# A change to a kernel

A Trainium2 kernel in raw Bass. Each change is traced through the code before it is run; then its result is given, and at the end why.

## The inputs

From the reference program:

~~~python
kernel_name = 'mk_macaron_d1_jaxref_r8_43d6f5'
~~~

The reference program's inputs, by name, type and shape:

~~~text
L0_attn_x: float32 [4, 1024, 256]
L0_attn_w_q: float32 [256, 256]
L0_attn_w_k: float32 [256, 256]
L0_attn_w_v: float32 [256, 256]
L0_attn_w_o: float32 [256, 256]
L0_attn_gate: float32 [1]
L0_attn_memories: float32 [4, 256, 256]
L0_attn_memory_norms: float32 [4, 256]
L0_ffn_w_gate: float32 [1024, 256]
L0_ffn_w_up: float32 [1024, 256]
L0_ffn_w_down: float32 [256, 1024]
~~~

## The kernel

This version passes the check below. Parts that the changes do not touch are left out, as marked.

~~~python
from contextlib import ExitStack
import concourse.bass as bass
from concourse import mybir
F32 = mybir.dt.float32
F32R = mybir.dt.float32r
BF16 = mybir.dt.bfloat16
ALU = mybir.AluOpType
ACT = mybir.ActivationFunctionType
AX = mybir.AxisListType
P = 128
B, S, D, F = 4, 1024, 256, 1024
HEADS, HD, MEM = 16, 16, 4
TOK = B * S
TILES = TOK // P
CT = 4
CW = CT * P
CHUNKS = TILES // CT
DK = D // P
FK = F // P
LN_EPS, MEM_EPS = 1e-5, 1e-6
SCALE = float(HD) ** -0.5
GROUPS, GH = 4, 4
BT = S // P
PARTS = 6 * HD
ROWS = PARTS + 3
VW = 2 * HD
MASKED = -1.0e30
UP = 4
UW = F // UP
# ... lines 30 to 33 left out
class Tally:
    def __init__(self, sem, credit=0, step=1):
        self.sem, self.credit, self.step = sem, credit, step
    def after(self, i):
        return (i + (self.credit + 1)) * self.step
    def give(self, eng):
        if self.credit:
            eng.sem_inc(self.sem, self.credit * self.step)
def quads():
    out = []
    for qc, kbs in enumerate(((0, 1, 2, 3), (4, 0, 5, 1, 6, 2, 7, 3))):
        for kb in kbs:
            q0 = max(qc * CW, kb * P)
            out.append((qc, kb, (qc + 1) * CW - q0, kb >= qc * CT))
    return out
QUADS = quads()
NQ = len(QUADS)
FIRST_QUAD, LAST_QUAD = (0, CT), (CT - 1, NQ - 1)
DIAG = [sum(q[3] for q in QUADS[:i]) for i in range(NQ)]
NDIAG = sum(q[3] for q in QUADS)
def score_units():
    out = []
    for qt in range(BT):
        out.append((qt, 0, GH, qt, 1, 3))
        four, two, one = qt // 4 * 4, qt % 4 // 2 * 2, qt % 2
        out += [(qt, h, 1, 0, 4, 0) for h in range(GH) if four]
        out += [(qt, h, 2, four, 2, 1) for h in range(0, GH, 2) if two]
        out += [(qt, 0, GH, four + two, 1, 2)] * one
    return out
UNITS = score_units()
NU = len(UNITS)
NU0 = sum(u[0] < CT for u in UNITS)
MX = CT * GH
SLOTS = 4
def after_groups(b, g, k):
    return (b + 1, g + k - GROUPS) if g + k >= GROUPS else (b, g + k)
RING = 3
# ... lines 71 to 77 stand in the diff
    walk2 = []
    for i in range(1, NQ + next1):
        walk2 += [("scores2", i, 0), ("scores2", i, 1), ("pv", i - 1)]
        if i == MAX0 and next1:
            walk2.append(("maxrows", 1, 0))
    walk2 += [("pv", NQ - 1)] * (not next1)
    if not next1:
        for phase, quad in enumerate(BEGIN):
            walk2.insert(walk2.index(("scores2", quad, 0)) if quad < NQ else -1, ("begin", phase))
    width = sum(w for _, _, w, _ in QUADS)
    out, units, dealt, walked = [], 0, 0, 0
    all1 = len(walk1) * CW
# ... lines 90 to 92 left out
    while walk2 or units < len(walk1):
        ready = ring[-RING]
        if walk2:
# ... lines 96 to 98 left out
            elif step[0] == "pv":
                ready = max(probs[step[1]], o_free if step[1] in FIRST_QUAD else 0)
            elif step[0] == "begin":
                ready = t
            elif units < RING:
# ... lines 104 to 106 left out
        if units < len(walk1) and not early and (not walk2 or ring[-RING] <= t or ready > ring[-RING]):
            ahead, u = walk1[units]
            t = max(t, ring[-RING]) + CW * PE_COL + (PE_DIAG if UNITS[u][5] == 3 else 0)
# ... lines 110 to 112 left out
            units, dealt = units + 1, dealt + CW
# ... lines 114 to 119 left out
        if step[0] == "scores2":
            _, _, w, diag = QUADS[step[1] % NQ]
# ... lines 122 to 128 left out
        elif step[0] == "pv":
            t += 4 * QUADS[step[1]][2] * PE_COL + 60
            if step[1] in LAST_QUAD:
                act = max(act, t + HOP) + CW * ACT_COL + ACT_STEP
                o_free = act + HOP
        elif step[0] == "begin":
            t += 1000
        else:
            t += P * PE_COL
            dve = max(dve, t + 500) + 200
            ring.append(dve + HOP)
# ... lines 140 to 146 stand in the diff
    out = []
    for steps in groups:
        out.append([])
        for step, *a in steps:
            ringed = step in RING_STEPS
            out[-1].append((step, a, n if ringed else None))
            n += ringed
    return out
def turns(last):
    return numbered([timeline(not last or g + 1 < GROUPS, not last or g + 2 < GROUPS) for g in range(GROUPS)], 0)
def count(turn_list):
    return sum(n is not None for steps in turn_list for _, _, n in steps)
# ... lines 159 to 168 left out
def build(nc, x, wg, wu, wd, wq, wk, wv, wo, memT, norms, gate, out):
    ctx = ExitStack()
    with ctx:
        def sem(name):
            return ctx.enter_context(nc.semaphore(name))
        def sb(name, shape, dt=F32, where=ctx):
            return where.enter_context(nc.sbuf_tensor(name, shape, dt))
        def pair(name, shape, where=ctx):
            return sb(name + "_h", shape, F32R, where), sb(name + "_l", shape, F32R, where)
        def first(n):
            return isinstance(n, int) and n == 0
        def is_last(c):
            return isinstance(c, int) and c == CHUNKS - 1
        q_parts = nc.dram_tensor("q_parts", [3, D, TOK], BF16, kind="Internal").ap()
# ... lines 183 to 188 stand in the diff
        wds = pair("wd", [P, FK, D])
        wos = pair("wo", [P, DK, D])
        ident = sb("ident", [P, P])
        ident_b = sb("ident_b", [P, P], BF16)
        ones_b = sb("ones_b", [P, GH * S // P], BF16)
        mean_w = sb("mean_w", [P, P])
        xT = pair("xT", [P, DK, CW])
        xn = sb("xn", [P, CT, D])
        ln_sb = {tag: (sb("stats" + tag, [P, CT, 6]), sb("mv" + tag, [P, CT, 2]),
                       sb("veps" + tag, [P, CT]), sb("rstd" + tag, [P, CT])) for tag in ("_f", "_p")}
        neg_half = sb("neg_half", [P, CT])
        gate_sb = sb("gate_sb", [P, 1])
        gate_e = sb("gate_e", [P, 1])
# ... lines 202 to 211 stand in the diff
            with ExitStack() as r:
                wqkvo_raw = sb("wqkvo_raw", [P, 4, DK, D], F32, r)
                memT_raw = sb("memT_raw", [P, MEM, DK, D], F32, r)
                wd_raw = sb("wd_raw", [P, FK, D], F32, r)
                with ExitStack() as r2:
                    wg_raw, wu_raw = sb("wg_raw", [P, DK, F], F32, r2), sb("wu_raw", [P, DK, F], F32, r2)
                memTs = pair("memTs", [P, MEM, DK, D], r)
            sig = pair("sig", [P, DK, S], att)
            xTp = pair("xTp", [P, DK, CW], att)
            elu = sb("elu", [P, DK, CW], F32, att)
            rest = sb("rest", [P, 2, CW], F32, att)
            part = [sb(f"part_{n}", [P, 2, CW], BF16, att) for n in "hml"]
            va = sb("va", [P, VA, HEADS, VW], F32, att)
            nrm = pair("nrm", [P, DK, MEM], att)
# ... lines 226 to 237 left out
            wmem = sb("wmem", [P, MEM], F32, att)
            coef = sb("coef", [P, BT, MEM], F32, att)
            silu = sb("silu", [P, 2, CW], F32, att)
            gT = pair("gT", [P, FK, CW], att)
        with ExitStack() as r:
            Q, K, Vg = ([None] * GROUPS for _ in range(3))
            def slot(g):
                Q[g] = sb(f"Q{g}", [P, 2, GH, CW], BF16, r)
                K[g] = sb(f"K{g}", [P, GH, S], BF16, r)
                Vg[g] = sb(f"Vg{g}", [P, BT, GH * VW], F32, r)
# ... lines 248 to 253 stand in the diff
            mask = sb("mask", [P, GH, P], BF16, r)
            part_mx = sb("part_mx", [P, 2, 2 * MX, SLOTS], F32, r)
            rmx = sb("rmx", [P, 2, 2 * MX], F32, r)
            mx_rest = sb("mx_rest", [CT * GH, 2, P], F32, r)
            mx_part = [sb(f"mx_{n}", [CT * GH, 2, P], BF16, r) for n in "hml"]
        big = [ctx.enter_context(nc.psum_tensor(f"big{i}", [P, 2 * CW], F32)) for i in range(2)]
        bank = [ctx.enter_context(nc.psum_tensor(f"bank{i}", [P, CW], F32)) for i in range(4)]
        def half(i):
            return big[i // 2][:, (i % 2) * CW:(i % 2 + 1) * CW]
        x0_in, x1_in, xr_in = sem("x0_in"), sem("x1_in"), sem("xr_in")
        w_in = {n: sem(f"{n}_in") for n in ("wd", "wqkvo", "memT", "small")}
        up_in = {n: [sem(f"{n}{i}_in") for i in range(UP)] for n in ("wg", "wu")}
        consts, ident_ok, mask_ok = sem("consts"), sem("ident_ok"), sem("mask_ok")
# ... lines 267 to 277 left out
        class Ffn:
            def __init__(self, tag):
                self.second = tag == "2"
                self.g_ready, self.u_ready = Tally(sem("g_ready" + tag)), Tally(sem("u_ready" + tag))
                self.silu_done = Tally(sem("silu_done" + tag), 2)
                self.mul_done = Tally(sem("mul_done" + tag), 2)
                self.hi_done = Tally(sem("hi_done" + tag))
                self.lo_done = Tally(sem("lo_done" + tag), 2)
                self.gated = gated2 if self.second else silu
                self.d_ready = Tally(sem("d_ready" + tag), 1)
# ... lines 288 to 294 stand in the diff
                return c * (2 * CT) + (CT if is_last(c) else 2 * CT)
            def proj_at(self, c):
                return 0 if first(c) else c * (2 * CT) - CT
        ffn1, ffn2 = Ffn("1"), Ffn("2")
        sp_hi, sp_lo, mwo_ready = sem("sp_hi"), sem("sp_lo"), Tally(sem("mwo_ready"))
        mwo_hi, mwo_lo = sem("mwo_hi"), Tally(sem("mwo_lo"), 2)
        gate_step = sem("gate_step")
        va_ones = sem("va_ones")
        qk_ready = Tally(sem("qk_ready"))
        ph_done, rest_done = Tally(sem("ph_done")), Tally(sem("rest_done"), 4)
        pm_done, pl_done = Tally(sem("pm_done")), Tally(sem("pl_done"), 4)
        part_out = [Tally(sem(f"part_out{o}"), 1, 48) for o in range(2)]
        min_done, qe_done = Tally(sem("min_done")), Tally(sem("qe_done"))
        sf_done, sh_done, sl_done = Tally(sem("sf_done"), 2), Tally(sem("sh_done")), Tally(sem("sl_done"), 2)
        v_ready, v_free = Tally(sem("v_ready")), Tally(sem("v_free"))
        va_out = [Tally(sem(f"va_out{t}"), 1, 16) for t in range(CT)]
        raw_ready, raw_step = Tally(sem("raw_ready")), sem("raw_step")
        rawT_done, raw_turned = Tally(sem("rawT_done")), Tally(sem("raw_turned"))
        rel_ready, rexp_done, rmax_done = Tally(sem("rel_ready")), Tally(sem("rexp_done")), Tally(sem("rmax_done"))
        am_ready, am_done = Tally(sem("am_ready")), Tally(sem("am_done"), 2)
        am_step = sem("am_step")
        stack_in = [Tally(sem(f"stack_in{g}"), 0, 16 * 19) for g in range(GROUPS)]
        k_ones = [sem(f"k_ones{g}") for g in range(GROUPS)]
        ones_ok, ones_out = sem("ones_ok"), sem("ones_out")
        s_ready, ring_free = Tally(sem("s_ready")), Tally(sem("ring_free"))
        slots_ok, mx_done = sem("slots_ok"), Tally(sem("mx_done"))
        st_ready, p_done = Tally(sem("st_ready")), Tally(sem("p_done"), 2)
        masked, pv_done = Tally(sem("masked")), Tally(sem("pv_done"), 2)
        mT_ready = Tally(sem("mT_ready"), 1)
        mh_done = Tally(sem("mh_done"))
        mm_done, ml_done = Tally(sem("mm_done")), Tally(sem("ml_done"))
        mrow_in = [Tally(sem(f"mrow_in{i}"), 1, 16 * 3) for i in range(2)]
        o_out = Tally(sem("o_out"), 1)
        O_out = [Tally(sem(f"O_out{qc}"), 1, 16) for qc in range(2)]
        def apart(eng):
            eng.nop(nofuse=True)
        def dve_stats(dve, ln, n, chunk):
# ... lines 332 to 335 left out
            for t in range(CT):
                dve.bn_stats(ln.stats[:, t, :], X[:, chunk * CT + t, :]).then_inc(ln.st_done, 1)
# ... lines 338 to 351 left out
        def dve_norm(dve, ln, n, chunk):
# ... lines 353 to 355 left out
            for t in range(CT):
                dve.tensor_scalar(xn[:, t, :], X[:, chunk * CT + t, :], ln.mv[:, t, 0:1], ln.rstd[:, t:t + 1],
                                  ALU.subtract, ALU.mult).then_inc(ln.xn_done, 1)
        def pe_xT(pe, ln, n, at):
# ... lines 360 to 362 left out
            for k in range(DK):
                for t in range(CT):
                    last = pe.transpose(at[k][:, t * P:(t + 1) * P], xn[:, t, k * P:(k + 1) * P], ident[:, :])
                last.then_inc(ln.xTr_done, 1)
# ... lines 367 to 375 left out
        def products(pe, dst, w, x_, wi, xi, nk):
            n = 0
            for k in range(nk):
                for a, b in ((0, 0), (0, 1), (1, 0)):
                    last = pe.matmul(dst, wi(w[a], k), xi(x_[b], k), start=n == 0, stop=n == 3 * nk - 1)
                    n += 1
            return last
# ... lines 383 to 392 left out
        def pe_down(pe, f, c, t, dst):
            for j in range(FK):
                if t == 0:
                    pe.wait_ge(f.lo_done.sem, f.lo_done.after(c * FK + j))
                for n, (a, b) in enumerate(((0, 0), (0, 1), (1, 0))):
                    last = pe.matmul(dst, gT[a][:, j, t * P:(t + 1) * P], wds[b][:, j, :],
                                     start=j == 0 and n == 0, stop=j == FK - 1 and n == 2)
            last.then_inc(f.d_ready.sem, 1)
# ... lines 401 to 405 left out
        def pe_proj(pe, f, c):
            for t in range(CT):
# ... lines 408 to 410 left out
                products(pe, dst, oT, wos, lambda a, k: a[:, k, t * P:(t + 1) * P],
# ... lines 412 to 435 left out
                    act_hi(act, f, c, j - 1)
                if n_next is not None and j == 4:
                    act_proj(act, f, c + 1)
            act_hi(act, f, c, FK - 1)
            if n_next is not None:
                act_xT(act, ln_f, n_next, bank)
        def act_proj(act, f, c):
            for k in range(DK):
                act.wait_ge(f.o_div.sem, f.o_div.after(c * DK + k))
                act.activation(oT[0][:, k, :], o_in[:, 0, k, :], ACT.Copy).then_inc(f.oh.sem, 1)
# ... lines 446 to 456 stand in the diff
                dve.tensor_tensor(oT[1][:, k, :], o_in[:, 0, k, :], oT[0][:, k, :].bitcast(F32),
                                  ALU.subtract).then_inc(f.ol.sem, 1)
        def dve_residual(dve, f, chunk, i0, scale):
            for t in range(CT):
                dve.wait_ge(f.d_ready.sem, f.d_ready.after(i0 + t))
                dve.scalar_tensor_tensor(X[:, chunk * CT + t, :], proj_bank(chunk, t)[:, 0:D], scale,
                                         X[:, chunk * CT + t, :], ALU.mult, ALU.add).then_inc(f.x_done.sem, 1)
        def dve_mul(dve, f, c, j):
            i = c * FK + j
            dve.wait_ge(f.silu_done.sem, f.silu_done.after(i))
            dve.wait_ge(f.u_ready.sem, f.u_ready.after(i))
            dve.wait_ge(f.lo_done.sem, f.lo_done.after(i - 2))
            dve.tensor_tensor(f.gated[:, j % 2, :], silu[:, j % 2, :], half(2 + j % 2),
                              ALU.mult).then_inc(f.mul_done.sem, 1)
        def dve_ffn(dve, f, c, n_next, next_chunk):
            for j in range(FK):
# ... lines 473 to 478 stand in the diff
                dve_residual(dve, f, next_chunk, f.proj_at(c + 1), 1.0)
                dve.wait_ge(f.x_done.sem, f.x_done.after(f.proj_at(c + 1) + (CT - 1)))
                dve_stats(dve, ln_f, n_next, next_chunk)
                dve_down(dve, f, c, (0, 1))
                dve_norm(dve, ln_f, n_next, next_chunk)
                dve_down(dve, f, c, (2,))
                dve_xT(dve, ln_f, n_next, bank)
                dve_down(dve, f, c, (3,))
            else:
                dve_down(dve, f, c, range(CT))
        def dve_down(dve, f, c, ts):
            for t in ts:
                i = f.down_at(c) + t
                dve.wait_ge(f.d_ready.sem, f.d_ready.after(i))
                dve.scalar_tensor_tensor(X[:, c * CT + t, :], bank[2 + t % 2][:, 0:D], 0.5,
                                         X[:, c * CT + t, :], ALU.mult, ALU.add).then_inc(f.x_done.sem, 1)
# ... lines 495 to 522 left out
            if b == B - 2:
                return tail_bank[0:2] if t == CT else tail_bank[2:4]
            return tail_bank[2 * (t % 2):2 * (t % 2) + 2]
        def down_bank(t):
            return main_bank[3 - t % 2][:, 0:D]
        ring_at = [bank[0], bank[1], bank[3]]
        def ring_done(b, n):
            return ring_free.after(b * PER_BATCH + (n + len(START)))
        def max_rows(eng, b, g, i):
            G = b * GROUPS + g
            for s, done in enumerate((mh_done, mm_done, ml_done)):
# ... lines 534 to 539 stand in the diff
            x_v = x.rearrange("(n p) d -> p n d", p=P)
            out_v = out.rearrange("(n p) d -> p n d", p=P)
            sp.dma_start(X[:, 0:CT, :], x_v[:, 0:CT, :]).then_inc(x0_in, 16)
            for i in range(UP):
                cols = slice(i * UW, (i + 1) * UW)
                sp.dma_start(wg_raw[:, :, cols], wg[:, :, cols]).then_inc(up_in["wg"][i], 16)
                sp.dma_start(wu_raw[:, :, cols], wu[:, :, cols]).then_inc(up_in["wu"][i], 16)
            sp.dma_start(wd_raw[:, :, :], wd).then_inc(w_in["wd"], 16)
            sp.dma_start(X[:, CT:2 * CT, :], x_v[:, CT:2 * CT, :]).then_inc(x1_in, 16)
            sp.dma_start(nrm_raw[:, :, :], norms).then_inc(w_in["small"], 16)
            sp.wait_ge(ones_ok, 1)
            for r in range(ROWS - PARTS):
                sp.dma_start(ones_dram[r, :].rearrange("(p n) -> p n", p=P), ones_b[:, :]).then_inc(ones_out, 16)
            sp.dma_start(gate_sb[:, :], gate.partition_broadcast(P)).then_inc(w_in["small"], 16)
# ... lines 554 to 556 left out
            for c in range(2, CHUNKS):
                sp.dma_start(X[:, c * CT:(c + 1) * CT, :], x_v[:, c * CT:(c + 1) * CT, :]).then_inc(xr_in, 16)
            for t in part_out + va_out:
                t.give(sp)
            def project_chunk(k):
                b, cc = k // 2, k % 2
                def parts(o, which=(0, 1, 2)):
                    dst = q_parts if o < DK else k_parts
                    for s in which:
                        done = (ph_done, pm_done, pl_done)[s]
                        sp.wait_ge(done.sem, done.after(k * 4 + o))
                        sp.dma_start(dst[s, (o % DK) * P:(o % DK + 1) * P, b * S + cc * CW:b * S + (cc + 1) * CW],
                                     part[s][:, o % 2, :]).then_inc(part_out[o % 2].sem, 16)
                def values(ts):
                    for t in ts:
                        sp.wait_ge(v_free.sem, v_free.after(k * CT + t))
                        sp.dma_start(v_dram[b, :, :, cc * CT + t, :].rearrange("g p e -> p g e"),
                                     va[:, t % VA, :, :].rearrange("p (g h) e -> p g (h e)", g=GROUPS)
# ... lines 575 to 591 left out
            def load(b, g):
                done = stack_in[g].sem
                def rows_of(parts, s, t0, n):
                    v = parts[s, g * GH * HD:(g + 1) * GH * HD, bass.ds(b * S + t0, n)]
                    return v.rearrange("(h d) t -> d h t", h=GH)
                for i in range(6):
                    rows = slice(i * HD, (i + 1) * HD)
                    for qc in range(2):
                        sp.dma_start(Q[g][rows, qc, :, :], rows_of(q_parts, Q_ROWS[i], qc * CW, CW)).then_inc(done, 16)
                    sp.dma_start(K[g][rows, :, :], rows_of(k_parts, K_ROWS[i], 0, S)).then_inc(done, 16)
# ... lines 602 to 613 left out
            for t in part_out:
                sp.wait_ge(t.sem, t.after(2 * CHUNKS - 1))
            for t in va_out:
                sp.wait_ge(t.sem, t.after(CHUNKS - 1))
            sp.wait_ge(sl_done.sem, sl_done.after(DK * CHUNKS - 1))
            sp.wait_ge(raw_turned.sem, raw_turned.after(CHUNKS - 1))
            load(0, 1)
            ones_rows(1)
            mrow_in[0].give(sp)
            mrow_in[1].give(sp)
# ... lines 624 to 635 stand in the diff
                    "h r e q -> (h r e) q"), Osb[:, qc, :]).then_inc(O_out[qc].sem, 16)
            def core_turn(b, last=False):
                plan = turns(last)
                for g in range(GROUPS):
                    G = b * GROUPS + g
                    if G:
                        store_o(G - 1, 1)
                    if not (last and g > 0):
                        if not first(G):
                            sp.wait_ge(pv_done.sem, pv_done.after(G * NQ - 1))
# ... lines 646 to 659 stand in the diff
            ones_rows(3)
            for b in range(B):
                core_turn(b, b == B - 1)
# ... lines 663 to 682 stand in the diff
            pool.memset(neg_half[:, :], -0.5).then_inc(consts, 1)
            pool.memset(ident[:, :], 0.0).then_inc(ident_ok, 1)
            pool.memset(mean_w[:, :], 1.0 / S).then_inc(consts, 1)
            pool.memset(ones_b[:, :], 1.0).then_inc(ones_ok, 1)
            pool.wait_ge(ident_ok, 1)
            pool.affine_select(out=ident[:, :], in_=ident[:, :], compare_op=ALU.not_equal, fill=1.0, base=0,
                               pattern=[[-1, P]], channel_multiplier=1).then_inc(consts, 1)
            pool.wait_ge(consts, 3)
            pool.tensor_copy(ident_b[:, :], ident[:, :]).then_inc(consts, 1)
            pool_rstd(pool, ln_f, 0)
            for t in (ffn1.lo_done, ffn2.lo_done, pl_done, sl_done):
                t.give(pool)
            def part_lo(k, o):
# ... lines 696 to 698 left out
                pool.tensor_tensor(part[2][:, o % 2, :], rest[:, o % 2, :], part[1][:, o % 2, :],
                                   ALU.subtract).then_inc(pl_done.sem, 1)
            def sig_lo(k, o):
                cols = slice(k % 2 * CW, (k % 2 + 1) * CW)
                pool.wait_ge(sh_done.sem, sh_done.after(k * DK + o))
                pool.tensor_tensor(sig[1][:, o, cols], elu[:, o, :], sig[0][:, o, cols].bitcast(F32),
                                   ALU.subtract).then_inc(sl_done.sem, 1)
            for c in range(CHUNKS):
# ... lines 707 to 709 left out
                for j in range(FK):
                    pool_lo(pool, ffn1, c, j)
                    if k == 0 and j == 4:
                        pool.wait_ge(mwo_ready.sem, mwo_ready.after(DK * MEM - 1))
                        pool.memset(va[:, :, :, HD:VW], 1.0).then_inc(va_ones, 1)
# ... lines 715 to 729 left out
            pool.affine_select(out=mask[:, :, :], in_=mask[:, :, :], compare_op=ALU.is_ge, fill=MASKED, base=0,
                               pattern=[[0, GH], [-1, P]], channel_multiplier=1).then_inc(mask_ok, 1)
# ... lines 732 to 738 left out
            def core_maxrows(b, g, i, done):
                m = 2 * (b * GROUPS + g) + i
                pool.wait_ge(ring_free.sem, done)
                pool.wait_ge(mrow_in[i].sem, mrow_in[i].after(b * GROUPS + (g - 1)))
# ... lines 743 to 747 left out
            def causal(G, i, pair):
                if QUADS[i % NQ][3]:
                    pool.wait_ge(p_done.sem, p_done.after((G * NQ + i) * 2 + pair))
                    h0 = (i % 2) * GH + 2 * pair
# ... lines 752 to 755 left out
            def core_turn(b, last=False):
                plan = turns(last)
                for g in range(GROUPS):
                    G = b * GROUPS + g
                    for step, a, n in plan[g]:
                        if step == "scores2":
                            causal(G, *a)
                        elif step == "maxrows":
                            core_maxrows(*after_groups(b, g, a[0]), a[1], ring_done(b, n))
                        elif step == "begin" and a[0] == 2:
                            pool_rstd(pool, ln_f, CHUNKS)
            for step, a, n in START:
                if step == "maxrows":
                    core_maxrows(0, *a, ring_done(0, n))
            causal(0, 0, 0)
# ... lines 771 to 777 stand in the diff
        def _(act):
            for t in (ffn1.silu_done, ffn2.silu_done):
                t.give(act)
            act.preload_act_table(ACT.Silu)
            def up_part(i):
                cols = slice(i * UW, (i + 1) * UW)
                for n, dst, src in (("wg", wgs, wg_raw), ("wu", wus, wu_raw)):
                    act.wait_ge(up_in[n][i], 16)
                    act.activation(dst[0][:, :, cols], src[:, :, cols], ACT.Copy).then_inc(up_hi, 1)
            def weights(j):
                if j < UP - 1:
                    up_part(j + 1)
                if j == 3:
                    act.wait_ge(w_in["wd"], 16)
                    for i in range(2):
                        rows = slice(i * FK // 2, (i + 1) * FK // 2)
                        act.activation(wds[0][:, rows, :], wd_raw[:, rows, :], ACT.Copy).then_inc(wd_hi, 1)
# ... lines 795 to 810 left out
            def high(k, o):
                act.wait_ge(qk_ready.sem, qk_ready.after(k * 4 + o))
                act.wait_ge(part_out[o % 2].sem, part_out[o % 2].after(k * 2 + o // 2 - 1))
                act.activation(part[0][:, o % 2, :], qk_bank(k, o), ACT.Copy).then_inc(ph_done.sem, 1)
            def middle(k, o):
                act.wait_ge(rest_done.sem, rest_done.after(k * 4 + o))
                act.activation(part[1][:, o % 2, :], rest[:, o % 2, :], ACT.Copy).then_inc(pm_done.sem, 1)
# ... lines 818 to 820 left out
            def sig_hi(k, o):
# ... lines 822 to 824 left out
                act.activation(sig[0][:, o, k % 2 * CW:(k % 2 + 1) * CW], elu[:, o, :],
# ... lines 826 to 840 left out
            def values(k, ts):
                for t in ts:
# ... lines 843 to 849 left out
                    act.activation(va[:, t % VA, :, 0:HD], v_bank(k, t).rearrange("p (h e) -> p h e", h=HEADS),
# ... lines 851 to 861 left out
            for c in range(CHUNKS):
                k = c - 1
                for j in range(FK):
# ... lines 865 to 871 left out
                    if k >= 0:
                        if j == 3:
                            act_xT(act, ln_p, k, xT_bank(k))
                        elif j == 4:
                            queries(k)
                        elif j == 5:
                            values(k, (0, 1))
                        elif j == 6:
# ... lines 880 to 882 left out
                        elif j == 7:
# ... lines 884 to 902 left out
            def exps(G, i, pair):
                w = QUADS[i % NQ][2]
                if pair == 0:
                    act.wait_ge(pv_done.sem, pv_done.after(G * NQ + i - 2))
                act.wait_ge(st_ready.sem, st_ready.after((G * NQ + i) * 2 + pair))
                st = big[pair][:, :].rearrange("p (h q) -> p h q", h=2)
                h0 = (i % 2) * GH + 2 * pair
                act.activation(PT[:, h0:h0 + 2, 0:w], st[:, :, 0:w], ACT.Exp, scale=SCALE).then_inc(p_done.sem, 1)
            def core_turn(b, last=False):
                plan = turns(last)
                for g in range(GROUPS):
                    G = b * GROUPS + g
                    for step, a, n in plan[g]:
                        if step == "scores2":
                            exps(G, *a)
                        elif step == "begin" and a[0] == 0:
                            act_proj(act, ffn2, 0)
                        elif step == "begin" and a[0] == 2:
                            act_xT(act, ln_f, CHUNKS, bank)
                        elif step == "pv" and a[0] in LAST_QUAD:
                            qc = LAST_QUAD.index(a[0])
                            act.wait_ge(pv_done.sem, pv_done.after(G * NQ + a[0]))
                            act.wait_ge(O_out[qc].sem, O_out[qc].after(G - 1))
                            act.activation(Osb[:, qc, :], bank[2][:, :], ACT.Copy).then_inc(o_out.sem, 1)
            max_rows(act, 0, 0, 0)
            max_rows(act, 0, 0, 1)
            act.wait_ge(am_done.sem, am_done.after(2 * B * BT - 1))
            exps(0, 0, 0)
            exps(0, 0, 1)
# ... lines 932 to 938 stand in the diff
        def _(dve):
            for f in (ffn1, ffn2):
                f.mul_done.give(dve)
                f.x_done.give(dve)
            def up_part(i):
                cols = slice(i * UW, (i + 1) * UW)
                for n, (w, raw) in enumerate(((wgs, wg_raw), (wus, wu_raw))):
                    dve.wait_ge(up_hi, 2 * i + n + 1)
                    dve.tensor_tensor(w[1][:, :, cols], raw[:, :, cols], w[0][:, :, cols].bitcast(F32),
                                      ALU.subtract).then_inc(up_lo, 1)
            def weights(j):
                if j < UP - 1:
                    up_part(j + 1)
                if j == 3:
                    for i in range(2):
                        rows = slice(i * FK // 2, (i + 1) * FK // 2)
                        dve.wait_ge(wd_hi, i + 1)
                        dve.tensor_tensor(wds[1][:, rows, :], wd_raw[:, rows, :], wds[0][:, rows, :].bitcast(F32),
# ... lines 957 to 973 left out
            def memories_wo(j):
                for i in (2 * j, 2 * j + 1):
                    dve.wait_ge(mwo_hi, i + 1)
                    at = (slice(None), i // MEM, slice((i % MEM) * D, (i % MEM + 1) * D))
                    dve.tensor_tensor(mwo[1][at], main_bank[i % 2][:, 0:D], mwo[0][at].bitcast(F32),
                                      ALU.subtract).then_inc(mwo_lo.sem, 1)
            def gates():
# ... lines 981 to 983 left out
                dve.reciprocal(g_mem[:, :], gate_d[:, :]).then_inc(gate_step, 1)
# ... lines 985 to 989 left out
            def residual_stats(c, t):
                dve.wait_ge(ffn1.d_ready.sem, ffn1.d_ready.after(c * CT + t))
                tile = X[:, c * CT + t, :]
# ... lines 993 to 1004 left out
            def low(k, o):
                dve.wait_ge(ph_done.sem, ph_done.after(k * 4 + o))
                dve.wait_ge(pl_done.sem, pl_done.after(k * 4 + (o - 2)))
                dve.tensor_tensor(rest[:, o % 2, :], qk_bank(k, o), part[0][:, o % 2, :],
# ... lines 1009 to 1025 left out
            def raw_clip(k):
# ... lines 1027 to 1031 left out
                if k % 2:
                    dve.wait_ge(raw_step, at + 4)
                    dve.reciprocal(rinv[:, :, :], rawc[:, :, :]).then_inc(raw_step, 1)
# ... lines 1035 to 1042 left out
            def relevance(b):
# ... lines 1044 to 1046 left out
                dve.tensor_reduce(rmax[:, :], rel[:, :], AX.X, ALU.max, negate=True).then_inc(rmax_done.sem, 1)
            def memory_weights(b):
                dve.wait_ge(rexp_done.sem, rexp_done.after(b))
                dve.reciprocal(rnorm[:, :], rsum[:, :]).then_inc(raw_step, 1)
# ... lines 1051 to 1057 left out
            def memory_add(b, t):
                at = mem_bank(b, t)
                for m in range(MEM):
                    if m % 2 == 0:
                        dve.wait_ge(am_ready.sem, am_ready.after((b * BT + t) * 2 + m // 2))
                    tile = X[:, b * BT + t, :]
                    last = dve.scalar_tensor_tensor(tile, at[m // 2][:, m % 2 * D:(m % 2 + 1) * D],
                                                    coef[:, t, m:m + 1], tile, ALU.mult, ALU.add)
                    if m % 2:
                        last.then_inc(am_done.sem, 1)
                        if m < MEM - 1:
                            dve.wait_ge(am_done.sem, am_done.after((b * BT + t) * 2))
                    else:
                        last.then_inc(am_step, 1)
# ... lines 1072 to 1117 left out
            def row_max(b, g, u, n, done):
                G = b * GROUPS + g
# ... lines 1120 to 1123 left out
                dve.tensor_reduce(part_mx[:, g % 2, col:col + (nh - 1) * CT + 1:CT, slot], s, AX.X,
                                  ALU.max).then_inc(ring_free.sem, 1)
                if u in (NU0 - 1, NU - 1):
# ... lines 1127 to 1130 left out
                    cols = slice(i * MX, (i + 1) * MX)
                    dve.tensor_reduce(rmx[:, g % 2, cols], part_mx[:, g % 2, cols, :], AX.X,
                                      ALU.max).then_inc(mx_done.sem, 1)
            def core_maxrows(b, g, i, n):
                m = 2 * (b * GROUPS + g) + i
                s = ring_at[ring_bank(n)][0:MX, 0:P]
                dve.wait_ge(mrow_in[i].sem, mrow_in[i].after(b * GROUPS + (g - 1)))
                dve.wait_ge(mT_ready.sem, mT_ready.after(m))
                apart(dve)
                dve.tensor_scalar(mx_part[0][:, i, :], s, -1.0, None, ALU.mult).then_inc(mh_done.sem, 1)
                dve.wait_ge(mh_done.sem, mh_done.after(m))
                dve.scalar_tensor_tensor(mx_rest[:, i, :], s, -1.0, mx_part[0][:, i, :], ALU.mult,
                                         ALU.subtract).then_inc(ring_free.sem, 1)
# ... lines 1144 to 1149 stand in the diff
                        elif step == "maxrows":
                            core_maxrows(*after_groups(b, g, a[0]), a[1], n)
                        elif step == "begin":
                            if a[0] == 0:
                                dve_proj_div(dve, ffn2, 0)
                                dve_proj_lo(dve, ffn2, 0)
                            elif a[0] == 1:
                                dve_residual(dve, ffn2, 0, 0, 1.0)
                                dve.wait_ge(ffn2.x_done.sem, ffn2.x_done.after(CT - 1))
                                dve_stats(dve, ln_f, CHUNKS, 0)
# ... lines 1160 to 1180 left out
            low(LAST, 3)
            start(START[EARLY:3 * EARLY])
            raw_sums(LAST)
            raw_clip(LAST)
            relevance(B - 1)
            start(START[3 * EARLY:4 * EARLY])
            memory_weights(B - 1)
            for t in range(BT):
                memory_add(B - 1, t)
                start(START[(4 + t) * EARLY:(5 + t) * EARLY])
# ... lines 1191 to 1197 stand in the diff
        def _(pe):
            pe.wait_ge(consts, 4)
            for f in (ffn1, ffn2):
                f.d_ready.give(pe)
            def weights(j):
                if j % (FK // UP) == 0:
                    pe.wait_ge(up_lo, 2 * (j // (FK // UP)) + 2)
            def memories_wo(j):
                pe.wait_ge(sp_lo, 2)
                for i in (2 * j, 2 * j + 1):
# ... lines 1208 to 1230 left out
            def norms_T(k):
                pe.wait_ge(rest_done.sem, rest_done.after(k * 4 + 2))
                pe.wait_ge(sl_done.sem, sl_done.after(k * DK + 1))
                products(pe, raw_bank(k)[0:MEM, :], nrm, sig, lambda a, kk: a[:, kk, :],
                         lambda a, kk: a[:, kk, k % 2 * CW:(k % 2 + 1) * CW], DK).then_inc(raw_ready.sem, 1)
# ... lines 1236 to 1246 left out
            def memory_tile(b, t):
                at = mem_bank(b, t)
                for hf in range(2):
                    products(pe, at[hf], sig, mwo, lambda a, k: a[:, k, t * P:(t + 1) * P],
                             lambda a, k: a[:, k, hf * CW:(hf + 1) * CW], DK).then_inc(am_ready.sem, 1)
# ... lines 1252 to 1254 left out
            for c in range(CHUNKS):
# ... lines 1256 to 1258 left out
                for j in range(FK):
# ... lines 1260 to 1268 left out
                    if c >= 3:
                        if j == 0:
                            memory_tile(mb, m0)
                        elif j == 1:
                            memory_tile(mb, m0 + 1)
                        elif j == 2:
                            added(mb, m0)
                            memory_tile(mb, m0 + 2)
                        elif j == 3:
# ... lines 1278 to 1305 left out
                for t in range(CT):
                    if t >= 2:
                        pe.wait_ge(ffn1.x_done.sem, ffn1.x_done.after(c * CT + t - 2))
                    elif k >= 0:
# ... lines 1310 to 1318 left out
            def tail(start):
# ... lines 1320 to 1343 left out
                for t in range(BT):
                    if t == 1:
                        pe.wait_ge(raw_step, B * RAW - 3)
                    elif t > 1:
# ... lines 1348 to 1350 left out
            pv_done.give(pe)
# ... lines 1352 to 1356 left out
            def scores1(b, g, u, s):
# ... lines 1358 to 1364 left out
                for j in range(nh):
                    last = pe.matmul(s[:, j * nk * P:(j + 1) * nk * P],
# ... lines 1367 to 1369 left out
                last.then_inc(s_ready.sem, 1)
            def scores2(b, g, i, pair):
                n = ((b * GROUPS + g) * NQ + i) * 2 + pair
                b, g = after_groups(b, g, i // NQ)
                qc, kb, w, _ = QUADS[i % NQ]
                G = b * GROUPS + g
                if i % NQ == 0 and pair == 0:
                    pe.wait_ge(k_ones[g], 16)
                if i % NQ in FIRST_QUAD and pair == 0:
                    pe.wait_ge(mrow_in[qc].sem, mrow_in[qc].after(G))
                pe.wait_ge(p_done.sem, p_done.after(n - 2))
                for j in range(2):
                    h = 2 * pair + j
                    last = pe.matmul(big[pair][:, j * CW:j * CW + w], K[g][0:ROWS, h, kb * P:(kb + 1) * P],
                                     Q[g][0:ROWS, qc, h, CW - w:CW], start=True, stop=True)
                last.then_inc(st_ready.sem, 1)
            def pv(b, g, i):
                qc, kb, w, diag = QUADS[i]
                G = b * GROUPS + g
# ... lines 1389 to 1392 left out
                else:
                    pe.wait_ge(p_done.sem, p_done.after((G * NQ + i) * 2 + 1))
                for h in range(GH):
                    last = pe.matmul(bank[2][h * VW:(h + 1) * VW, CW - w:CW], Vg[g][:, kb, h * VW:(h + 1) * VW],
                                     PT[:, (i % 2) * GH + h, 0:w], start=i in FIRST_QUAD, stop=i in LAST_QUAD)
                last.then_inc(pv_done.sem, 1)
            def core_maxrows(b, g, i, s):
                pe.wait_ge(mx_done.sem, mx_done.after(2 * (b * GROUPS + g) + i))
                pe.transpose(s[0:MX, 0:P], rmx[:, g % 2, i * MX:(i + 1) * MX], ident[:, :]).then_inc(mT_ready.sem, 1)
            def core_turn(b, last=False):
                plan = turns(last)
                for g in range(GROUPS):
                    for step, a, n in plan[g]:
# ... lines 1406 to 1408 left out
                        elif step == "scores2":
                            scores2(b, g, *a)
                        elif step == "pv":
                            pv(b, g, a[0])
                        elif step == "maxrows":
                            s = next_bank(b, n)
                            core_maxrows(*after_groups(b, g, a[0]), a[1], s)
                        elif step == "begin":
                            if a[0] == 1:
                                pe.wait_ge(ring_free.sem, ring_done(b, count(plan) - 1))
                                pe_proj(pe, ffn2, 0)
                            elif a[0] == 2:
# ... lines 1421 to 1425 left out
                    if step == "scores1":
                        scores1(0, *a, s)
                    else:
                        core_maxrows(0, *a, s)
            tail(start)
            pe.wait_ge(am_done.sem, am_done.after(2 * B * BT - 1))
            start(START[(4 + BT) * EARLY:])
            scores2(0, 0, 0, 0)
            scores2(0, 0, 0, 1)
            for b in range(B):
# ... lines 1436 to 1442 stand in the diff
            pe_ffn(pe, ffn2, CHUNKS - 1, None)
_INS = ("x", "wg", "wu", "wd", "wq", "wk", "wv", "wo", "memT", "norms", "gate")
def kernel(L0_attn_x, L0_attn_w_q, L0_attn_w_k, L0_attn_w_v, L0_attn_w_o, L0_attn_gate, L0_attn_memories,
           L0_attn_memory_norms, L0_ffn_w_gate, L0_ffn_w_up, L0_ffn_w_down):
    import numpy as np
    import concourse.bacc as bacc
    from concourse.bass_utils import run_bass_kernel_spmd
    def by_partition(w):
        k, n = w.shape
        return w.reshape(k // P, P, n).transpose(1, 0, 2)
# ... lines 1453 to 1465 left out
    for name in _INS:
        a = np.ascontiguousarray(data[name])
        arrays["in_" + name] = a
        args.append(nc.dram_tensor("in_" + name, a.shape, mybir.dt.from_np(a.dtype), kind="ExternalInput").ap())
    args.append(nc.dram_tensor("out_0", (TOK, D), F32, kind="ExternalOutput").ap())
    build(nc, *args)
    r = run_bass_kernel_spmd(nc, [arrays], core_ids=[0])
    return r.results[0]["out_0"].reshape(B, S, D)
~~~

## The check

Each version is built for the chip and then run in the instruction-level simulator with its race detector on. The run must end, and the outputs must be finite and agree with the reference within bounds. A version can fail by a data race, a semaphore race, a deadlock, NaN or inf, wrong values, a read of memory that it has not written, or a refusal by the build. The simulator fills memory that was never written with NaN and refuses most reads of bytes that still belong to an earlier tile. The race detector takes semaphore waits and drains, with what follows from them, as order. Queue order serves between TensorE's matmuls and transposes, except in the row-tile case below; on another engine it does not order a compute instruction's write after an earlier compute instruction's read, whatever the distance. It also counts as data races, when nothing orders them, two engines on one PSUM bank and 32-partition quadrant, reads included; two matmuls from different row tiles of one tiling mode into one bank and quadrant; and two Pool instructions in which different Q7 cores both read or both write the same 16 partitions, the cores being counted from each operand's start partition. A wait on an engine's compute instruction covers its earlier compute instructions. Most reads of SBUF or PSUM bytes last written under another tensor's name are refused, padding included.

## Change 1, to the kernel above

~~~diff
--- before.py
+++ after.py
@@ -71,7 +71,7 @@
 MAX0 = 3
 LEAD = 100
 KEEP = 2
-BEGIN = (7, 9, NQ)
+BEGIN = (2, 4, 8)
 PE_COL, PE_DIAG, DVE_UNIT, ACT_COL, ACT_STEP, POOL_MASK, HOP = 0.42, 280, 690, 0.84, 170, 350, 60
 def timeline(next1, next2):
     walk1 = [(1, u) for u in range(NU0, NU)] * next1 + [(2, u) for u in range(NU0)] * next2
@@ -140,7 +140,7 @@
     return out
 LEAD = 100
 MAX0 = 3
-BEGIN = (7, 9, NQ)
+BEGIN = (2, 4, 8)
 KEEP = 2
 RING_STEPS = ("scores1", "maxrows")
 def numbered(groups, n):
@@ -183,6 +183,7 @@
         k_parts = nc.dram_tensor("k_parts", [3, D, TOK], BF16, kind="Internal").ap()
         v_dram = nc.dram_tensor("v_groups", [B, GROUPS, P, BT, GH * VW], F32, kind="Internal").ap()
         ones_dram = nc.dram_tensor("ones_rows", [ROWS - PARTS, GH * S], BF16, kind="Internal").ap()
+        r_dram = nc.dram_tensor("o_sums", [B, HEADS, S], F32, kind="Internal").ap()
         o_dram = nc.dram_tensor("o_groups", [B, GROUPS, GH, 2, HD, S], F32, kind="Internal").ap()
         X = sb("X", [P, TILES, D])
         wgs, wus = pair("wg", [P, DK, F]), pair("wu", [P, DK, F])
@@ -202,10 +203,6 @@
         gate_d = sb("gate_d", [P, 1])
         g_mem = sb("g_mem", [P, 1])
         g_loc = sb("g_loc", [P, 1])
-        with ExitStack() as r:
-            oT = pair("oT", [P, DK, CW], r)
-            o_in = sb("o_in", [P, 2, DK, CW], F32, r)
-            gated2 = sb("gated2", [P, 2, CW], F32, r)
         with ExitStack() as att:
             mwo = pair("mwo", [P, DK, MEM * D], att)
             wqs, wks, wvs = (pair(n, [P, DK, D], att) for n in ("wq", "wk", "wv"))
@@ -248,6 +245,11 @@
             for g in (2, 3):
                 slot(g)
             Osb = sb("Osb", [P, 2, CW], F32, r)
+            den = sb("den", [P, HEADS * S // P], F32, r)
+            with ExitStack() as f2:
+                oT = pair("oT", [P, DK, CW], f2)
+                o_in = sb("o_in", [P, 2, DK, CW], F32, f2)
+                gated2 = sb("gated2", [P, 2, CW], F32, f2)
             slot(1)
             PT = sb("PT", [P, 2 * GH, CW], F32, r)
             slot(0)
@@ -288,7 +290,7 @@
                 self.x_done = Tally(sem("x_done" + tag), 2)
                 if self.second:
                     self.o_in = Tally(sem("o_in_done"), 0, 16)
-                    self.o_rec, self.o_div = Tally(sem("o_rec")), Tally(sem("o_div"))
+                    self.o_div = Tally(sem("o_div"))
                     self.oh, self.ol = Tally(sem("oh")), Tally(sem("ol"))
                     self.stored = sem("out_stored")
             def down_at(self, c):
@@ -446,11 +448,11 @@
         def dve_proj_div(dve, f, c):
             dve.wait_ge(f.o_in.sem, f.o_in.after(c * 2 * HEADS + (2 * HEADS - 1)))
             for k in range(DK):
-                dve.reciprocal(o_in[:, 1, k, :], o_in[:, 1, k, :]).then_inc(f.o_rec.sem, 1)
-            for k in range(DK):
-                dve.wait_ge(f.o_rec.sem, f.o_rec.after(c * DK + k))
                 dve.scalar_tensor_tensor(o_in[:, 0, k, :], o_in[:, 0, k, :], g_loc[:, 0:1], o_in[:, 1, k, :],
                                          ALU.mult, ALU.mult).then_inc(f.o_div.sem, 1)
+        def dve_sums(dve, b):
+            dve.wait_ge(den_in.sem, den_in.after(b * HEADS + HEADS - 1))
+            dve.reciprocal(den[:, :], den[:, :]).then_inc(den_done, 1)
         def dve_proj_lo(dve, f, c):
             for k in range(DK):
                 dve.wait_ge(f.oh.sem, f.oh.after(c * DK + k))
@@ -473,6 +475,8 @@
                 dve_mul(dve, f, c, j)
                 if n_next is not None and j == 2:
                     dve_proj_div(dve, f, c + 1)
+                if c == 1 and j == 6:
+                    dve_sums(dve, B - 1)
                 if n_next is not None and j == 4:
                     dve_proj_lo(dve, f, c + 1)
             if n_next is not None:
@@ -534,6 +538,7 @@
                 eng.wait_ge(done.sem, done.after(2 * G + i))
                 dst = Q[g][PARTS + s:PARTS + s + 1, i, :, :].rearrange("o h (t q) -> o (h t) q", q=P)
                 eng.dma_start(dst, mx_part[s][:, i, :]).then_inc(mrow_in[i].sem, 16)
+        den_in, den_done, r_out = Tally(sem("den_in"), 0, 16), sem("den_done"), Tally(sem("r_out"), 0, 16)
         block = ctx.enter_context(nc.Block())
         @block.sync
         def _(sp):
@@ -624,12 +629,26 @@
             for t in O_out:
                 t.give(sp)
             def load_o(b, cc):
+                sp.wait_ge(r_out.sem, r_out.after(b))
                 for head in range(HEADS):
                     rows = slice(head % (HEADS // DK) * HD, (head % (HEADS // DK) + 1) * HD)
-                    for part in range(2):
-                        sp.dma_start(o_in[rows, part, head // (HEADS // DK), :],
-                                     o_dram[b, head // GH, head % GH, part, :, cc * CW:(cc + 1) * CW]
-                                     ).then_inc(ffn2.o_in.sem, 16)
+                    cols = slice(cc * CW, (cc + 1) * CW)
+                    sp.dma_start(o_in[rows, 0, head // (HEADS // DK), :],
+                                 o_dram[b, head // GH, head % GH, 0, :, cols]).then_inc(ffn2.o_in.sem, 16)
+                    sp.dma_start(o_in[rows, 1, head // (HEADS // DK), :],
+                                 r_dram[b, head, cols].partition_broadcast(HD)).then_inc(ffn2.o_in.sem, 16)
+            def load_sums(b):
+                for t in O_out:
+                    sp.wait_ge(t.sem, t.after(b * GROUPS + GROUPS - 1))
+                for head in range(HEADS):
+                    n = P // HEADS
+                    sp.dma_start(den[head * n:(head + 1) * n, :],
+                                 o_dram[b, head // GH, head % GH, 1, 0, :].rearrange("(x q) -> x q", x=n)
+                                 ).then_inc(den_in.sem, 16)
+            def store_sums(b):
+                sp.wait_ge(den_done, b + 1)
+                sp.dma_start(r_dram[b, :, :].rearrange("h (x q) -> (h x) q", x=P // HEADS), den[:, :]
+                             ).then_inc(r_out.sem, 16)
             def store_o(G, qc):
                 sp.wait_ge(o_out.sem, o_out.after(2 * G + qc))
                 sp.dma_start(o_dram[G // GROUPS, G % GROUPS, :, :, :, qc * CW:(qc + 1) * CW].rearrange(
@@ -646,14 +665,15 @@
                         load(*after_groups(b, g, 3))
                     if not (last and g == GROUPS - 1):
                         max_rows(sp, *after_groups(b, g, 1), 0)
-                    else:
-                        for t in O_out:
-                            sp.wait_ge(t.sem, t.after(GROUPS - 1))
-                        sp.wait_ge(pv_done.sem, pv_done.after((B * GROUPS - 1) * NQ - 1))
-                        load_o(0, 0)
+                    if b and g == 0:
+                        load_sums(b - 1)
+                    elif b and g == 1:
+                        store_sums(b - 1)
                     store_o(G, 0)
                     if not (last and g == GROUPS - 1):
                         max_rows(sp, *after_groups(b, g, 1), 1)
+                    if last and g == 2:
+                        load_o(0, 0)
             sp.wait_ge(am_done.sem, am_done.after(2 * B * BT - 1))
             load(0, 2)
             ones_rows(2)
@@ -663,20 +683,20 @@
             store_o(B * GROUPS - 1, 1)
             sp.wait_ge(ffn2.ol.sem, ffn2.ol.after(DK - 1))
             load_o(0, 1)
-            for t in O_out:
-                sp.wait_ge(t.sem, t.after(B * GROUPS - 1))
+            load_sums(B - 1)
             def ffn2_pair(b, last=False):
                 for cc in range(2):
                     c = b * 2 + cc
                     if not last:
                         sp.wait_ge(ffn2.ol.sem, ffn2.ol.after((c + 1) * DK + (DK - 1)))
                         load_o(b + 1, cc)
+                    if c == 1:
+                        store_sums(B - 1)
                     sp.wait_ge(ffn2.x_done.sem, ffn2.x_done.after(ffn2.down_at(c) + (CT - 1)))
-                    sp.dma_start(out_v[:, bass.ds(c * CT, CT), :],
-                                 X[:, bass.ds(c * CT, CT), :]).then_inc(ffn2.stored, 16)
-            with sp.Fori(0, B - 1) as b:
-                ffn2_pair(b)
-            ffn2_pair(B - 1, True)
+                    sp.dma_start(out_v[:, c * CT:(c + 1) * CT, :],
+                                 X[:, c * CT:(c + 1) * CT, :]).then_inc(ffn2.stored, 16)
+            for b in range(B):
+                ffn2_pair(b, b == B - 1)
             sp.wait_ge(ffn2.stored, 16 * CHUNKS)
         @block.gpsimd
         def _(pool):
@@ -771,7 +791,7 @@
             causal(0, 0, 1)
             for b in range(B):
                 core_turn(b, b == B - 1)
-            with pool.Fori(0, CHUNKS - 1) as c:
+            for c in range(CHUNKS - 1):
                 pool_ffn(pool, ffn2, c, c + (CHUNKS + 1))
             pool_ffn(pool, ffn2, CHUNKS - 1, None)
         @block.scalar
@@ -932,7 +952,7 @@
             for b in range(B):
                 core_turn(b, b == B - 1)
             act.preload_act_table(ACT.Silu)
-            with act.Fori(0, CHUNKS - 1) as c:
+            for c in range(CHUNKS - 1):
                 act_ffn(act, ffn2, c, c + (CHUNKS + 1))
             act_ffn(act, ffn2, CHUNKS - 1, None)
         @block.vector
@@ -1144,6 +1164,8 @@
             def core_turn(b, last=False):
                 plan = turns(last)
                 for g in range(GROUPS):
+                    if b and g == 1:
+                        dve_sums(dve, b - 1)
                     for step, a, n in plan[g]:
                         if step == "scores1":
                             row_max(*after_groups(b, g, a[0]), a[1], n, ring_done(b, n))
@@ -1191,7 +1213,7 @@
             start(START[(4 + BT) * EARLY:])
             for b in range(B):
                 core_turn(b, b == B - 1)
-            with dve.Fori(0, CHUNKS - 1) as c:
+            for c in range(CHUNKS - 1):
                 dve_ffn(dve, ffn2, c, c + (CHUNKS + 1), c + 1)
             dve_ffn(dve, ffn2, CHUNKS - 1, None, None)
         @block.tensor
@@ -1436,7 +1458,7 @@
                 core_turn(b, b == B - 1)
             pe.wait_ge(p_done.sem, p_done.after(2 * B * GROUPS * NQ - 1))
             pe.wait_ge(o_out.sem, o_out.after(2 * B * GROUPS - 1))
-            with pe.Fori(0, CHUNKS - 1) as c:
+            for c in range(CHUNKS - 1):
                 pe.wait_ge(ln_f.xl_done, c * DK + (CHUNKS + 1) * DK)
                 pe_ffn(pe, ffn2, c, c + (CHUNKS + 1))
             pe.wait_ge(ln_f.xl_done, 2 * CHUNKS * DK)
~~~

### Trace

1. The hunks in order.
   - `BEGIN` goes from (7, 9, NQ) to (2, 4, 8), in both places.
   - `r_dram` is added in DRAM as [4, 16, 1024].
   - `oT`, `o_in` and `gated2` leave their own stack. They now sit in `f2`, after `Osb` and the new `den`, under `slot(1)`.
   - `o_rec` goes. `dve_proj_div` loses its reciprocals, and `dve_sums` is added.
   - `dve_ffn` calls `dve_sums` at c == 1, j == 6.
   - `den_in`, `den_done` and `r_out` are new semaphores.
   - `load_o` reads sums from `r_dram`. `load_sums` and `store_sums` are new.
   - The SP `core_turn` places the sums at g = 0 and g = 1, and `load_o(0, 0)` at the last batch's g = 2.
   - The `Fori` loops become Python loops on every engine.
   - DVE `core_turn` runs `dve_sums(b - 1)` before group 1.

2. Space. `den` is HEADS*S/P = 512 floats per 4 partitions' worth: 16*1024/128 = 128 floats, 512 B.
   - Correction to that wording: 128 floats per partition, 512 B.
   - In `r`, four slots take 4*20480 = 81920, `Osb` 4096, `den` 512, `PT` 16384, `mask` 1024, `part_mx` 1024, `rmx` 256, `mx_rest` 1024 and `mx_part` 1536. The sum is 107776 B.
   - The base tensors come to about 100004 B, so the total is near 207780 against about 208 KiB. The gap is about 5 KiB.
   - `att` is larger by its printed tensors alone. With `gT` at 32768, `silu` 4096 and the rest it exceeds 108000, and it does not change. The peak therefore does not grow from `den`.

3. Overlay. Inside `f2`, `oT` takes 8192, `o_in` 8192 and `gated2` 4096. In `slot(1)`, `Q1` takes 8192, `K1` 8192 and `Vg1` 4096. The overlay is exact.
   - Does `load_o(0, 0)` in the last turn at g = 2 overwrite `K1` while group 1 (G = 13) still reads it?
   - SP first runs `store_o(14, 0)`, which waits `o_out.after(28)`. ACT raises that after `pv_done.after(14*12 + 3)`.
   - That `pv_done` wait on PE covers all of G = 13's scores and pv matmuls. The question closes at `sp.wait_ge(o_out.sem, o_out.after(2 * G + qc))`.
   - ACT's write of `oT` follows `o_div`, and `o_div` follows `o_in`, so it inherits the order. `gated2` is later still.

4. The 512 B shift of `slot(1)`, `PT` and `slot(0)` against `att`. `Vg1` now ends at 66048 in the stack and reaches 512 B into `part_l` (65536 to 67584).
   - `load(0, 1)` follows `sp.wait_ge(t.sem, t.after(2 * CHUNKS - 1))` for each `part_out`, so those bytes are dead. This closes.
   - `den` (45056 to 45568) lies over the start of `xTp`. Its first write is in turn 1, after the projections.
   - `silu` and `gT` start above 71000, clear of `f2` and `den`, so `den` survives into ffn2.

5. `BEGIN`. In the last group `walk1` is empty and `walk2` holds ("scores2", 2, 0), (4, 0) and (8, 0), so every `index` call finds its entry.
   - PE at phase 1 waits `ring_done(b, count(plan) - 1)`. Group 3 has no ringed step, so this completes.
   - Does phase 0 starve? DVE waits `o_in`, which SP issues at the end of g = 2 after `max_rows` of group 3. Nothing there needs group 3's begin.
   - `proj_bank` is left out. Phases 0 and 1 already ran between pv steps on `bank[2]` before, and the printed lines show no new bank. Phase 2's body on PE is also left out, so nothing is claimed for it.

6. New operands. `load_sums` reads `o_dram[..., 1, 0, :]`, 1024 values, as 8 rows of 128 into `den[head*8:...]`.
   - `store_sums` writes `"h (x q) -> (h x) q"` with x = 8. The 128 rows by 128 columns match.
   - `o_in` DMAs stay at 32 per chunk, so `c * 2 * HEADS + 31` still holds.
   - The numerator is multiplied by the stored reciprocal, so the values agree.

7. Order of the first sums. Turn 1, g = 0: SP runs `store_o(3, 1)`, then `load_sums(0)` waits `O_out[0]` and `O_out[1]` at index 3, both already issued. The 16 DMAs bring `den_in` to 256.
   - DVE before g = 1 waits `den_in.after(15)` = 256, then does the reciprocal and sets `den_done` = 1.
   - SP at g = 1 runs `store_sums(0)`: wait `den_done` 1, then a DMA reading `den` into `r_dram[0]` and incrementing `r_out`. No cycle appears.

8. Turn 2, g = 0: `load_sums(1)` writes `den` by DMA. Has the DMA of `store_sums(0)` finished reading `den`?
   - Its only completion signal is `r_out`. The waits on the way are `o_out`, `O_out.after(7)`, the `m*_done` waits in `max_rows`, and `pv_done`.
   - `O_out` belongs to other DMAs. `den_done` >= 1 was met before the store was issued.
   - The only wait on `r_out` is in `load_o`, first reached in turn 3 at g = 2.
   - Both DMAs go out on SP. The Trainium skill's DMA page says that completion is not FIFO per issuing engine, and that the order an author has is the completion semaphore.
   - So the read of `den` by `store_sums(0)` and the write of `den` by `load_sums(1)` have no order.
   - The in-place reciprocal `dve.reciprocal(den[:, :], den[:, :])` of `dve_sums(1)` waits only `den_in` 512, so it is unordered with that read too.

9. The same pattern repeats at turn 3 (`store_sums(1)` against `load_sums(2)`).
   - After the turns, `load_sums(3)` follows `store_sums(2)`. The last `r_out` wait before it is `load_o(0, 1)` with `r_out.after(0)` = 16, which does not cover the third store.

10. A second fault: the `r_out` wait itself. By turn 3, g = 2, `store_sums(0)`, (1) and (2) have been issued, each adding 16 on one semaphore with no `r_out` wait between them.
    - `sp.wait_ge(r_out.sem, r_out.after(0))` asks for 16, while up to 48 may arrive.
    - The skill's DMA page warns that two in-flight DMAs sharing a semaphore can fill each other's count. This is a semaphore race, reached a turn later than step 8.

11. ffn2. At c = 1, SP waits `ol` of chunk 2, given by DVE at c = 1, j == 4. It then runs `load_o(1, 1)` and `store_sums(3)`, which waits `den_done` 4 from j == 6.
    - `load_sums(3)` was issued before the loop, so `den_in` reaches 1024. There is no deadlock.
    - `load_o(3, 0)` waits `r_out` 64, all the stores.

12. Weighing. Space, overlay, counts and cycles close. What stays open is the reuse of `den` with no wait on the store that reads it, first met in turn 2. The shared-count `r_out` wait comes in turn 3. In real time the small store is long finished, but the detector asks for a wait. The forecast is a data race on `den`. The main doubt is whether the detector counts DMAs of one queue as ordered.

Verdict before the run: it fails with a data race (chance of passing: 27 in 100).

### Result

The version passed the check. It also gave the right result on a Trainium2 chip.

## Why change 1 passed

A near version failed with a data race:

~~~text
RaceCondition: Single-core race (core 0)
WRITE(gT_l) without proper synchronization with prior op WRITE(den) that updates den_in to 784, but this WRITE only waited on den_in >= 768. The prior op is SDMA packets on HWDGE queue of SP (qSPDynamicHW) engines 0,1,2,3,4,5,6,7 (#700 on engine 0).
Prior Instruction I-1056 :  SP DMACopy wait:S[O_out1]>=272 out=[dt.float32@den_set:[[128, 8], [1, 128]]] in=[dt.float32@o_groups_set+1589248:[[128, 8], [1, 128]]] queue=qSPDynamicHW mode=Copy oob_is_err=True cce_op=AluOpType.bypass single_packet=False ant_dge_precooked=True  update:S[den_in]+=16
[cut]
~~~

From that version to this one:

~~~diff
--- before.py
+++ after.py
@@ -246,4 +246,5 @@
                 slot(g)
             Osb = sb("Osb", [P, 2, CW], F32, r)
+            den = sb("den", [P, HEADS * S // P], F32, r)
             with ExitStack() as f2:
                 oT = pair("oT", [P, DK, CW], f2)
@@ -253,5 +254,4 @@
             PT = sb("PT", [P, 2 * GH, CW], F32, r)
             slot(0)
-            den = sb("den", [P, HEADS * S // P], F32, r)
             mask = sb("mask", [P, GH, P], BF16, r)
             part_mx = sb("part_mx", [P, 2, 2 * MX, SLOTS], F32, r)
~~~

The near version fails through the position of `den`. With `den` after `slot(0)`, its bytes lie under `gT_l`. `load_sums(B - 1)` writes `den` just before ffn2: wait `O_out1` 272 = (15 + 2)·16, source offset 1589248 (batch 3, head 0, sums row), and it raises `den_in` from 768 to 784. The `gT_l` write had waited only for 768, three earlier batches of 256.

Here `den = sb("den", ...)` follows `Osb`, at 45056 to 45568 of the stack. That is the start of `xTp`, which no printed ffn2 line uses, so `gT` stays clear.

The other risk is `load_sums(b)` overwriting `den` while the previous store reads it. `sp.wait_ge(t.sem, t.after(b * GROUPS + GROUPS - 1))` covers it. It waits for `store_o` DMAs issued after `store_sums(b - 1)`, and both have 128 rows, hence k = 16. The deciding rule comes from the Trainium skill's DMA page: when a later descriptor of one engine's queue completes, an earlier one has finished reading. That the checker credits this order is likely; no message shows it.

The trace in hindsight. Step 8 is wrong. It says "`O_out` belongs to other DMAs" and applies "completion is not FIFO per issuing engine". That warning concerns a later DMA on fewer engines and unfinished writes; here the hazard is an earlier read, and `store_o` uses the same 16 engines. Turn 2's wait `O_out.after(7)` needs stores issued after `store_sums(0)`, so `den` is free. The in-place reciprocal follows through `den_in` 512. Step 9 falls likewise: `load_sums(3)` waits for index 15.

Step 10 is wrong too. The semaphore increment lands after every earlier write of its engine, so the same `O_out` wait also proves store 0's `r_out` increments landed before `store_sums(1)` is issued. The passing version has no such second fault. The two open points that step 12 weighs, and its forecast of a data race on `den`, fall with steps 8 to 10.

Step 4 did place `den` over `xTp` and clear of `gT`, the point the near version broke. Step 2's description of the size was muddled; 512 B per partition is right.

To carry over. When a buffer is refilled by DMA after a DMA read it, check whether a waited-for DMA was issued later on the same queue and covers the same engines: its completion proves the earlier read done. When a new tensor overlays an older stack, compute which old tensor shares its bytes and whether a later phase still writes it.
